# A change to a kernel

A Trainium2 kernel in Tile. Each change is traced through the code before it is run; then its result is given, and at the end why.

## The inputs

From the reference program:

~~~python
kernel_name = 'mk_xattn_ffn_d1_seqx_r4_08d96b'
~~~

The reference program's inputs, by name, type and shape:

~~~text
x: float32 [16, 256, 256]
ctx_1024: float32 [16, 256, 256]
L0_xattn_w_q: float32 [256, 256]
L0_xattn_w_k: float32 [256, 256]
L0_xattn_w_v: float32 [256, 256]
L0_xattn_w_o: float32 [256, 256]
L0_ffn_q_node_w: float32 [15, 256]
L0_ffn_q_node_b: float32 [15]
L0_ffn_q_w1: float32 [16, 256, 64]
L0_ffn_q_b1: float32 [16, 64]
L0_ffn_q_w2: float32 [16, 64, 256]
L0_ffn_q_b2: float32 [16, 256]
L0_ffn_k_node_w: float32 [15, 256]
L0_ffn_k_node_b: float32 [15]
L0_ffn_k_w1: float32 [16, 256, 64]
L0_ffn_k_b1: float32 [16, 64]
L0_ffn_k_w2: float32 [16, 64, 256]
L0_ffn_k_b2: float32 [16, 256]
L0_ffn_v_node_w: float32 [15, 256]
L0_ffn_v_node_b: float32 [15]
L0_ffn_v_w1: float32 [16, 256, 64]
L0_ffn_v_b1: float32 [16, 64]
L0_ffn_v_w2: float32 [16, 64, 256]
L0_ffn_v_b2: float32 [16, 256]
~~~

## The kernel

This version passes the check below.

~~~python
from contextlib import ExitStack
import concourse.bass as bass
import concourse.tile as tile
from concourse import mybir
from concourse.masks import make_identity
from concourse._compat import with_exitstack
FP = mybir.dt.float32
BF = mybir.dt.bfloat16
I32 = mybir.dt.int32
AF = mybir.ActivationFunctionType
ALU = mybir.AluOpType
AX = mybir.AxisListType
P = 128
NB, S, D = 16, 256, 256
T = NB * S
NH, DH = 16, 16
HR = 32
G = P // HR
HCH = NH // G
NF, NL, NN, HW = 3, 16, 15, 64
PB = 2
TP = PB * S
NP = NB // PB
NT = TP // P
DC = D // P
HC = NL * HW // P
NJ = T // P + NL - 1
EPS = 1e-5
MASKED = -1e30
@with_exitstack
def xattn_ffn(ctx: ExitStack, tc: tile.TileContext, x, ctxT, wq, wk, wv, wo,
              node_w, node_b, w1, b1, w2, b2, out):
    nc = tc.nc
    PS = bass.MemoryType.PSUM
    ET = mybir.EngineType
    const = ctx.enter_context(tc.tile_pool(name="const", bufs=1))
    xs = [nc.dram_tensor(f"xs_{f}", (NL * (P + T), D), FP, kind="Internal").ap() for f in range(NF)]
    ys = [nc.dram_tensor(f"ys_{f}", (NJ * P, D), FP, kind="Internal").ap() for f in range(NF)]
    xres = const.tile([P, T // P, D], FP, tag="xres", name="xres")
    ident = const.tile([P, P], FP, tag="ident", name="ident")
    make_identity(nc, ident)
    later = const.tile([P, S], FP, tag="later", name="later")
    nc.gpsimd.memset(later, 0.0)
    nc.gpsimd.affine_select(out=later, in_=later, compare_op=ALU.is_ge, fill=MASKED, base=P,
                            pattern=[[-1, S]], channel_multiplier=1)
    own, first = [], []
    for e in range(2):
        for dst, n, row in ((own, DH, DH * e), (first, 1, DH * (1 - e))):
            t = const.tile([P, 1], FP, tag=f"rows{e}{n}", name=f"rows{e}{n}")
            with tc.tile_pool(name="setup", bufs=1) as pool:
                w = pool.tile([P, G, n], FP, tag=f"w{e}{n}", name=f"w{e}{n}")
                nc.gpsimd.memset(w, 0.0)
                nc.gpsimd.affine_select(out=w, in_=w, compare_op=ALU.not_equal, fill=1.0, base=-row,
                                        pattern=[[-HR, G], [-1, n]], channel_multiplier=1)
                nc.vector.tensor_reduce(t, w.rearrange("p g n -> p (g n)"), AX.X, ALU.add)
            dst.append(t)
    scaled = []
    for e in range(2):
        t = const.tile([P, 1], FP, tag=f"scaled{e}", name=f"scaled{e}")
        nc.vector.tensor_scalar(t, own[e], DH ** -0.5, None, ALU.mult)
        scaled.append(t)
    above = const.tile([P, P], BF, tag="above", name="above")
    nc.gpsimd.memset(above, 1.0)
    nc.gpsimd.affine_select(out=above, in_=above, compare_op=ALU.is_gt, fill=0.0, base=0,
                            pattern=[[1, P]], channel_multiplier=-1)
    every = const.tile([P, P], BF, tag="every", name="every")
    nc.gpsimd.memset(every, 1.0)
    region = const.tile([P, NF, NL], FP, tag="region", name="region")
    nc.gpsimd.iota(region, pattern=[[0, NF], [P + T, NL]], base=P, channel_multiplier=0,
                   allow_small_or_imprecise_dtypes=True)
    number = const.tile([P, 1], FP, tag="number", name="number")
    nc.gpsimd.iota(number, pattern=[[0, 1]], base=0, channel_multiplier=1,
                   allow_small_or_imprecise_dtypes=True)
    leaves = const.tile([P, T // P, NF, NL], BF, tag="leaves", name="leaves")
    dest = const.tile([P, T // P, NF], FP, tag="dest", name="dest")
    dest_i = const.tile([P, T // P, NF], I32, tag="dest_i", name="dest_i")
    ones = const.tile([P, NT * NF, 1], FP, tag="ones", name="ones")
    nc.gpsimd.memset(ones, 1.0)
    parts = const.tile([P, 2 * NT], FP, tag="parts", name="parts")
    nc.gpsimd.memset(parts, -1.0 / D)
    eps = const.tile([P, 2 * NT], FP, tag="eps", name="eps")
    nc.gpsimd.memset(eps, EPS)
    total = const.tile([P, NF * NL], BF, tag="total", name="total")
    nb_sb = const.tile([P, 1], FP, tag="nb", name="nb_sb")
    nc.gpsimd.memset(nb_sb, 0.0)
    for e in range(2):
        nc.gpsimd.dma_start(out=nb_sb[HW * e:HW * e + NF * NN, :], in_=node_b.rearrange("o n -> n o"))
    leafw = ctx.enter_context(tc.tile_pool(name="leafw", bufs=2))
    AFTER = {"reuse_waits": "tile"}
    b1_sb = const.tile([HW, NF, NL // 2, 2], FP, tag="b1", name="b1_sb")
    for e in range(2):
        nc.gpsimd.dma_start(out=b1_sb[:, :, :, e],
                            in_=b1[e * HW:(e + 1) * HW, :].rearrange("h (f c) -> h f c", f=NF))
    w1_sb, w2_sb = {}, {}
    def leaf_weights(f, pool, engine):
        w1_sb[f] = pool.tile([P, DC, NL * HW], FP, tag="w1", name=f"w1_{f}")
        engine.dma_start(out=w1_sb[f], in_=w1[f].rearrange("(c p) n -> p c n", p=P))
        w2_sb[f] = pool.tile([HW + 1, NL, D], FP, tag="w2", name=f"w2_{f}")
        engine.dma_start(out=w2_sb[f][0:HW], in_=w2[f].rearrange("(l h) n -> h l n", h=HW))
        engine.dma_start(out=w2_sb[f][HW:HW + 1], in_=b2[f:f + 1])
    nc.scalar.preload_act_table_set("natural_log_exp_and_others")
    late = ctx.enter_context(tc.tile_pool(name="late", bufs=2))
    def first_stage(stack):
        one = stack.enter_context(tc.tile_pool(name="one", bufs=1))
        two = stack.enter_context(tc.tile_pool(name="two", bufs=2))
        three = stack.enter_context(tc.tile_pool(name="three", bufs=3))
        six = stack.enter_context(tc.tile_pool(name="six", bufs=6))
        ps = stack.enter_context(tc.tile_pool(name="ps_c", bufs=1, space=PS))
        banks = [[ps.tile([P, TP], FP, tag=f"b{i}{g}", name=f"bank{i}{g}") for g in range(G)] for i in range(2)]
        xts, cts = {}, {}
        def load_x(p):
            xts[p] = xres[:, p * NT:(p + 1) * NT, :]
            nc.sync.dma_start(out=xts[p], in_=x[p * TP:(p + 1) * TP, :].rearrange("(t p) d -> p t d", p=P))
        def load_ctx(p):
            cts[p] = two.tile([P, DC, TP], FP, tag="ctx", name=f"ctx_{p}")
            nc.sync.dma_start(out=cts[p], in_=ctxT[:, p * TP:(p + 1) * TP].rearrange("(c p) t -> p c t", p=P))
        load_x(0)
        load_ctx(0)
        def weight(name, src):
            t = one.tile([P, DC, src.shape[1]], FP, tag=name, name=name)
            nc.sync.dma_start(out=t, in_=src.rearrange("(c p) n -> p c n", p=P))
            return t
        wk_sb, wq_sb, wv_sb, wo_sb = (weight(n, w) for n, w in (("wk", wk), ("wq", wq), ("wv", wv), ("wo", wo)))
        nw_sb = one.tile([P, DC, HW], FP, tag="nw", name="nw")
        nc.gpsimd.memset(nw_sb, 0.0)
        nc.sync.dma_start(out=nw_sb[:, :, 0:NF * NN], in_=node_w.rearrange("(c p) n -> p c n", p=P))
        vas, mxs = [], []
        for i in range(2):
            va = one.tile([P, NT, NH, HR], FP, tag=f"va{i}", name=f"va{i}")
            nc.gpsimd.memset(va, 0.0)
            nc.gpsimd.memset(va[:, :, :, DH:DH + 1], 1.0)
            vas.append(va)
            mx = one.tile([P, 2, G, HR], FP, tag=f"mx{i}", name=f"mx{i}")
            nc.gpsimd.memset(mx, 0.0)
            mxs.append(mx)
        spots, used = [banks[0] + banks[1]], [0]
        def bank():
            used[0] += 1
            return spots[0][(used[0] - 1) % len(spots[0])]
        qTs, kTs, aTs, xns, xnTs, gos, ways, sofar = {}, {}, {}, {}, {}, {}, {}, {}
        sums = one.tile([P, 2 * NT], FP, tag="sums", name="sums")
        negm = one.tile([P, 2 * NT], FP, tag="negm", name="negm")
        squares = one.tile([P, 2 * NT], FP, tag="squares", name="squares")
        def add_up(p, tiles):
            for t in tiles:
                junk = two.tile([P, D], BF, tag="junka", name=f"junks_{p}_{t}")
                nc.scalar.activation(junk, xts[p][:, t, :], AF.Identity, accum_out=sums[:, t:t + 1])
        def means(a, b):
            nc.vector.tensor_tensor(negm[:, a:b], sums[:, a:b], parts[:, a:b], ALU.mult)
        def spread(k, p, tiles):
            for t in tiles:
                junk = two.tile([P, D], BF, tag="junka", name=f"junkq_{k}_{p}_{t}")
                nc.scalar.activation(junk, xts[p][:, t, :], AF.Square, bias=negm[:, 4 * k + t:4 * k + t + 1],
                                     accum_out=squares[:, 4 * k + t:4 * k + t + 1])
        scales, logs = {}, {}
        def roots(a, b, name):
            n = b - a
            ve = three.tile([P, 2 * NT], FP, tag="ve", name=f"ve{name}")[:, 0:n]
            nc.vector.scalar_tensor_tensor(ve, squares[:, a:b], 1.0 / D, eps[:, a:b], ALU.mult, ALU.add)
            ln = three.tile([P, 2 * NT], FP, tag="ln", name=f"ln{name}")[:, 0:n]
            nc.scalar.activation(ln, ve, AF.Ln)
            y = three.tile([P, 2 * NT], FP, tag="y0", name=f"y0{name}")[:, 0:n]
            nc.scalar.activation(y, ln, AF.Exp, scale=-0.5)
            logs[0] = ve, y
        def rstd(a, b, name):
            ve, y = logs[0]
            t = three.tile([P, 2 * NT], FP, tag="yt", name=f"yt{name}")[:, 0:b - a]
            nc.vector.tensor_tensor(t, ve, y, ALU.mult)
            nc.vector.scalar_tensor_tensor(t, t, -0.5, y, ALU.mult, ALU.mult)
            rs = two.tile([P, 2 * NT], FP, tag="rs", name=f"rs{name}")
            nc.vector.scalar_tensor_tensor(rs[:, a:b], t, 1.5, y, ALU.add, ALU.mult)
            nm = two.tile([P, 2 * NT], FP, tag="nm", name=f"nm{name}")
            nc.vector.tensor_tensor(nm[:, a:b], negm[:, a:b], rs[:, a:b], ALU.mult)
            scales[0] = rs, nm
        def normalise(k, p, tiles):
            kind = "ab"[k]
            if tiles[0] == 0:
                pool = late if k else one
                xns[kind, p] = pool.tile([P, NT, D], FP, tag="xn" + kind, name=f"xn{kind}{p}")
            rs, nm = scales[0]
            for t in tiles:
                i = 4 * k + t
                nc.gpsimd.tensor_scalar(xns[kind, p][:, t, :], xts[p][:, t, :], rs[:, i:i + 1], nm[:, i:i + 1],
                                        ALU.mult, ALU.add)
        def turn(kind, p, h):
            if h == 0:
                xnTs[kind, p] = one.tile([P, DC, TP], FP, tag="xnT" + kind, name=f"xnT{kind}_{p}")
            pt = bank().rearrange("p (c t) -> p c t", c=DC)
            for c in range(DC):
                for t in range(2):
                    nc.tensor.transpose(pt[:, c, t * P:(t + 1) * P], xns[kind, p][:, 2 * h + t, c * P:(c + 1) * P], ident)
            nc.scalar.copy(xnTs[kind, p][:, :, h * S:(h + 1) * S], pt)
        def project(p, m, w, src, dst, scale, bias):
            pk = bank()
            for d in range(DC):
                nc.tensor.matmul(pk, w[:, d, m * P:(m + 1) * P], src[:, d, :], start=(d == 0), stop=(d == DC - 1))
            for e in range(2):
                nc.scalar.activation(dst[:, 2 * m + e, :], pk, AF.Identity, scale=scale[e], bias=bias[e])
        def queries(p, m):
            if m == 0:
                qTs[p] = two.tile([P, HCH, TP], FP, tag="xqT", name=f"xqT_{p}")
            project(p, m, wq_sb, xnTs["a", p], qTs[p], scaled, (0.0, 0.0))
        def keys(p, m):
            if m == 0:
                kTs[p] = two.tile([P, HCH, TP], FP, tag="xkT", name=f"xkT_{p}")
                aTs[p] = two.tile([P, DC, TP], FP, tag="aT", name=f"aT_{p}")
            project(p, m, wk_sb, cts[p], kTs[p], own, first)
        def values(p, h):
            pv = bank()
            for t in range(2):
                for d in range(DC):
                    at = (2 * h + t) * P
                    nc.tensor.matmul(pv[:, t * D:(t + 1) * D], cts[p][:, d, at:at + P], wv_sb[:, d, :],
                                     start=(d == 0), stop=(d == DC - 1))
            nc.scalar.copy(vas[p % 2][:, 2 * h:2 * h + 2, :, 0:DH], pv.rearrange("p (t h d) -> p t h d", t=2, d=DH))
        def residual(p, h):
            po = bank()
            for t in range(2):
                for d in range(DC):
                    at = (2 * h + t) * P
                    nc.tensor.matmul(po[:, t * D:(t + 1) * D], aTs[p][:, d, at:at + P], wo_sb[:, d, :],
                                     start=(d == 0), stop=(d == DC - 1))
            for t in range(2):
                xt = xts[p][:, 2 * h + t, :]
                nc.vector.tensor_tensor_reduce(xt, po[:, t * D:(t + 1) * D], xt, 1.0, 0.0, ALU.add, ALU.add,
                                               sums[:, NT + 2 * h + t:NT + 2 * h + t + 1])
        turned_nodes, backs = {}, {}
        def nodes(p, a=0, n=NT):
            w = n // 2 * P
            pn = bank()[:, 0:w]
            for d in range(DC):
                for e in range(2):
                    at = a * P + e * w
                    nc.tensor.matmul(pn[HW * e:HW * e + HW], nw_sb[:, d, :], xnTs["b", p][:, d, at:at + w],
                                     start=(d == 0), stop=(d == DC - 1), skip_group_check=True)
            tn = one.tile([P, D], FP, tag="tn", name=f"tn_{p}_{a}")
            nc.scalar.activation(tn[:, 0:w], pn, AF.Identity, bias=nb_sb)
            turned_nodes[p, a] = tn
        def back(p, a=0, n=NT):
            tn = turned_nodes.pop((p, a))
            pt = bank()[:, 0:n * HW].rearrange("p (j r) -> p j r", r=P)
            for j in range(n // 2):
                nc.tensor.transpose(pt[:, j, :], tn[:, j * P:(j + 1) * P], ident)
            gos[p, a] = two.tile([P, NT, NF * NN], FP, tag="go", name=f"go_{p}_{a}")[:, 0:n]
            for e in range(2):
                nc.vector.tensor_scalar(gos[p, a][:, e * n // 2:(e + 1) * n // 2], pt[:, :, HW * e:HW * e + NF * NN], 0.0, None, ALU.is_ge)
        def route(p, a=0, n=NT):
            go = gos.pop((p, a)).rearrange("p t (f n) -> p (t f) n", f=NF)
            way = ones[:, 0:n * NF]
            for k in (1, 2, 4):
                nxt = two.tile([P, NT * NF, k, 2], FP, tag=f"w{2 * k}", name=f"way{2 * k}_{p}_{a}")[:, 0:n * NF]
                way = below(nxt, k, way, go)
            gos[p, a], ways[p, a] = go, way
        def below(nxt, k, way, go):
            nc.vector.tensor_tensor(nxt[:, :, :, 1], way, go[:, :, k - 1:2 * k - 1], ALU.mult)
            nc.vector.tensor_tensor(nxt[:, :, :, 0], way, nxt[:, :, :, 1], ALU.subtract)
            return nxt.rearrange("p t n e -> p t (n e)")
        def arrive(p, a=0, n=NT):
            t0 = p * NT + a
            at = leaves[:, t0:t0 + n].rearrange("p t f l -> p (t f) l")
            below(at.rearrange("p t (k e) -> p t k e", e=2), 8, ways.pop((p, a)), gos.pop((p, a)))
            for t in range(t0, t0 + n + (t0 + n == T // P)):
                sofar[t] = total if t == T // P else six.tile([P, NF * NL], BF, tag="sofar", name=f"sofar_{t}")
                if t == 0:
                    nc.gpsimd.memset(sofar[t], 0.0)
                else:
                    nc.gpsimd.tensor_tensor(sofar[t], sofar[t - 1],
                                            leaves[:, t - 1].rearrange("p f l -> p (f l)"), ALU.add)
        rows = []
        def counts(p, a=0, n=NT):
            t0 = p * NT + a
            pc = bank()[:, 0:n * NF * NL].rearrange("p (t l) -> p t l", t=n)
            for t in range(n):
                nc.tensor.matmul(pc[:, t, :], above, leaves[:, t0 + t].rearrange("p f l -> p (f l)"),
                                 start=True, stop=False)
                nc.tensor.matmul(pc[:, t, :], every, sofar[t0 + t], start=False, stop=True)
            rk = two.tile([P, NT, NF * NL], FP, tag="rk", name=f"rk_{t0}")[:, 0:n]
            nc.vector.tensor_tensor(rk, pc, region.rearrange("p f l -> p (f l)").unsqueeze(1)
                                    .to_broadcast([P, n, NF * NL]), ALU.add)
            rw = rk.rearrange("p t (f l) -> p (t f) l", f=NF)
            nc.vector.tensor_tensor(rw, rw, leaves[:, t0:t0 + n].rearrange("p t f l -> p (t f) l"), ALU.mult)
            nc.vector.tensor_reduce(dest[:, t0:t0 + n].rearrange("p t f -> p (t f)"), rw, AX.X, ALU.add)
            nc.vector.tensor_tensor(dest_i[:, t0:t0 + n], dest[:, t0:t0 + n], dest[:, t0:t0 + n], ALU.max)
            rows.extend((f, t0 + t, xns["b", p][:, a + t, :]) for f in range(NF) for t in range(n))
            rows.sort(key=lambda r: r[0] if r[1] >= (NP - 2) * NT else -1)
        scatters, ending = {f: [] for f in range(NF)}, [False]
        zero = one.tile([P, D], FP, tag="tn", name="zero")
        nc.gpsimd.memset(zero, 0.0)
        def zeros():
            for f in range(NF):
                z = nc.gpsimd.dma_start(out=xs[f].rearrange("(l r) d -> r l d", l=NL)[0:P],
                                        in_=zero.unsqueeze(1).to_broadcast([P, NL, D]))
                tc.add_to_no_dep_group(f"xs_{f}", z.ins)
                scatters[f].append(z)
        def send(n):
            if ending[0]:
                n = min(n, sum(f == 0 or t < (NP - 2) * NT for f, t, _ in rows))
            for f, t, row in rows[:n]:
                s = nc.gpsimd.indirect_dma_start(
                    out=xs[f], out_offset=bass.IndirectOffsetOnAxis(ap=dest_i[:, t, f:f + 1], axis=0),
                    in_=row, in_offset=None)
                if scatters[f]:
                    tc.declare_no_dep(s.ins, group=f"xs_{f}", reason="each token has a row of its own")
                tc.add_to_no_dep_group(f"xs_{f}", s.ins)
                scatters[f].append(s)
            del rows[:n]
        at2, probabilities = {}, {}
        def maxima(bk, p, b, c):
            q, k = qTs[p][:, c, b * S:(b + 1) * S], kTs[p][:, c, b * S:(b + 1) * S]
            for qt in range(2):
                for g in range(G):
                    r = slice(HR * g, HR * g + HR)
                    nc.tensor.matmul(bk[g][:, qt * P:(2 * qt + 1) * P], q[r, qt * P:(qt + 1) * P],
                                     k[r, 0:(qt + 1) * P], start=True, stop=True)
            h = DH * (1 - c % 2)
            for g in range(G):
                for qt in range(2):
                    n = (qt + 1) * P
                    junk = two.tile([P, S], BF, tag="junk", name=f"junk_{p}_{b}_{c}_{qt}_{g}")
                    nc.vector.tensor_tensor_reduce(junk[:, 0:n], bk[g][:, qt * P:qt * P + n], later[:, S - n:], -1.0,
                                                   -MASKED, ALU.add, ALU.min, mxs[c % 2][:, qt, g, h:h + 1])
        def turn_max(bk, p, b, c):
            pm = bk[2][:, 0:S]
            for qt in range(2):
                nc.tensor.transpose(pm[:, qt * P:(qt + 1) * P], mxs[c % 2][:, qt].rearrange("p h r -> p (h r)"), ident)
            q = qTs[p][:, c, b * S:(b + 1) * S]
            nc.vector.tensor_tensor(q, pm, q, ALU.add)
        def probs(bk, p, b, c):
            q, k = qTs[p][:, c, b * S:(b + 1) * S], kTs[p][:, c, b * S:(b + 1) * S]
            for kt in range(2):
                for g in range(G):
                    r = slice(HR * g, HR * g + HR)
                    nc.tensor.matmul(bk[g][:, 0:3 * P].rearrange("p (k n) -> p k n", n=P)[:, kt:3 - kt:2 - kt, :],
                                     k[r, kt * P:(kt + 1) * P], q[r, kt * P:], start=True, stop=True)
            pT = two.tile([P, G, 3, P], FP, tag="pT", name=f"pT_{p}_{b}_{c}")
            pf = pT.rearrange("p g k n -> p g (k n)")
            for g in range(G):
                nc.scalar.activation(pf[:, g, :], bk[g][:, 0:3 * P], AF.Exp)
            probabilities[p, b, c] = pT
        def causal(p, b, c):
            pf = probabilities[p, b, c].rearrange("p g k n -> p g (k n)")
            nc.gpsimd.affine_select(out=pf[:, :, 0:S], in_=pf[:, :, 0:S], compare_op=ALU.is_ge, fill=0.0, base=0,
                                    pattern=[[0, G], [0, 2], [1, P]], channel_multiplier=-1)
        def weighted(bk, p, b, c):
            pT = probabilities.pop((p, b, c))
            av = bk[0][:, 0:S]
            for kt in range(2):
                for g in range(G):
                    r = slice(HR * g, HR * g + HR)
                    nc.tensor.matmul(av[r, kt * P:], vas[p % 2][:, 2 * b + kt, 8 * (c // 2) + 2 * g + c % 2, :],
                                     pT[:, g, kt:3 - kt:2 - kt, :],
                                     start=(kt == 0), stop=(kt == 1), skip_group_check=True)
            tv = two.tile([P, S // HR, HR], FP, tag="tv", name=f"tv_{p}_{b}_{c}")
            nc.vector.transpose(tv.rearrange("p n r -> p (n r)"), av)
            rd = three.tile([P, S // HR], FP, tag="rd", name=f"rd_{p}_{b}_{c}")
            nc.vector.reciprocal(rd, tv[:, :, DH])
            m, e = divmod(c, 2)
            if e == 0:
                at2[b, m] = two.tile([P, S // HR, 2, DH], FP, tag="at2", name=f"at2_{p}_{b}_{m}")
            a = at2[b, m]
            nc.gpsimd.tensor_tensor(a[:, :, e, :], tv[:, :, 0:DH],
                                    rd.unsqueeze(2).to_broadcast([P, S // HR, DH]), ALU.mult)
        def turned_back(p, b, c):
            m, e = divmod(c, 2)
            if e == 1:
                nc.vector.transpose(aTs[p][:, m, b * S:(b + 1) * S], at2[b, m].rearrange("p n e d -> p (n e d)"))
        STEPS = PB * HCH
        last = NP - 1
        def beside(p, s):
            nxt, far, prev, old = p + 1, p + 2, p - 1, p - 2
            plan = {i: ([], [], []) for i in range(STEPS)}
            def put(i, where, f, *args):
                plan[i][where].append(lambda: f(*args))
            def norm(i, k, q, tiles, name):
                a, b = 4 * k + tiles[0], 4 * k + tiles[-1] + 1
                put(i, 2, means, a, b)
                put(i, 2, spread, k, q, tiles)
                put(i, 2, roots, a, b, name)
                put(i, 2, rstd, a, b, name)
                put(i, 2, normalise, k, q, tiles)
            if p > last:
                if s == 0:
                    put(0, 0, turn, "b", last, 0)
                    put(0, 0, nodes, last, 0, 2)
                    put(0, 1, back, last, 0, 2)
                    put(0, 2, route, last, 0, 2)
                    put(0, 2, arrive, last, 0, 2)
                else:
                    put(1, 1, residual, last, 1)
                    put(1, 1, counts, last, 0, 2)
                    norm(1, 1, last, (2, 3), "half1")
                    put(1, 2, turn, "b", last, 1)
                    put(1, 2, nodes, last, 2, 2)
                    put(1, 2, back, last, 2, 2)
                    put(1, 2, route, last, 2, 2)
                    put(1, 2, arrive, last, 2, 2)
                    put(1, 2, counts, last, 2, 2)
                return plan[s]
            if p == last:
                put(0, 0, residual, prev, 0)
                put(0, 0, route, old)
                put(0, 0, arrive, old)
                put(1, 0, counts, old)
                put(1, 2, means, NT, NT + 2)
                put(1, 2, spread, 1, prev, (0, 1))
                put(2, 0, residual, prev, 1)
                put(2, 2, means, NT + 2, 2 * NT)
                put(2, 2, spread, 1, prev, (2, 3))
                put(3, 0, roots, NT, 2 * NT, "last")
                put(3, 2, rstd, NT, 2 * NT, "last")
                put(3, 2, normalise, 1, prev, range(NT))
                put(4, 1, turn, "b", prev, 0)
                put(4, 2, turn, "b", prev, 1)
                put(5, 0, nodes, prev)
                put(5, 1, back, prev)
                put(6, 0, route, prev)
                put(6, 0, arrive, prev)
                put(6, 0, residual, last, 0)
                put(6, 1, counts, prev)
                put(6, 2, means, NT, NT + 2)
                put(6, 2, spread, 1, last, (0, 1))
                put(7, 0, roots, NT, NT + 2, "half0")
                put(7, 2, rstd, NT, NT + 2, "half0")
                put(7, 2, normalise, 1, last, (0, 1))
                return plan[s]
            for i in range(2):
                put(3 * i, 0, queries, nxt, i)
                put(4 + i, 0, keys, nxt, i)
            if old >= 0:
                put(0, 0, route, old)
                put(1, 0, arrive, old)
                put(3, 0, counts, old)
            ahead = p + 3
            if far < NP:
                put(0, 2, load_ctx, far)
                put(4, 1, turn, "a", far, 0)
                put(5, 1, turn, "a", far, 1)
            if p == 0:
                put(0, 2, load_x, 3)
                put(0, 2, add_up, 2, range(NT))
                norm(1, 0, 2, range(NT), "2")
                put(2, 2, add_up, 3, range(NT))
                put(3, 2, means, 0, NT)
                put(3, 2, spread, 0, 3, range(NT))
            elif ahead < NP:
                put(0, 2, means, 0, NT)
                put(0, 2, spread, 0, ahead, (0, 1))
                put(1, 2, spread, 0, ahead, (2, 3))
            if prev >= 0:
                put(1, 0, residual, prev, 0)
                put(2, 0, residual, prev, 1)
                put(2, 2, means, NT, 2 * NT)
                put(2, 2, spread, 1, prev, range(NT))
            first, end = 0 if ahead < NP else NT, 2 * NT if prev >= 0 else NT
            if first < end:
                at = 3 if p else 4
                plan[at][0].insert(0, lambda: roots(first, end, f"{p}"))
                put(at + 1, 0, rstd, first, end, f"{p}")
            if ahead + 1 < NP:
                put(4, 2, load_x, ahead + 1)
            for i in range(2):
                tiles = (2 * i, 2 * i + 1)
                if prev >= 0:
                    put(4 + i, 2, normalise, 1, prev, tiles)
                    put(5 + i, 1, turn, "b", prev, i)
                if ahead < NP:
                    put(6 + i, 2, normalise, 0, ahead, tiles)
                if ahead + 1 < NP:
                    put(6 + i, 2, add_up, ahead + 1, tiles)
                put(6 + i, 0, values, nxt, i)
            if prev >= 0:
                plan[7][0].insert(0, lambda: nodes(prev))
                put(7, 1, back, prev)
            return plan[s]
        LATER = {2: lambda: leaf_weights(0, leafw, nc.gpsimd), 12: lambda: leaf_weights(1, leafw, nc.gpsimd), 6: zeros}
        for f in (load_x, load_ctx):
            f(1)
        load_x(2)
        for p in range(2):
            add_up(p, range(NT))
            means(0, NT)
            spread(0, p, range(NT))
            roots(0, NT, f"start{p}")
            rstd(0, NT, f"start{p}")
            normalise(0, p, range(NT))
            for h in range(2 - 2 * p):
                keys(0, h)
            for h in range(2):
                turn("a", p, h)
            for h in range(2 - 2 * p):
                queries(0, h)
            for h in range(2 - 2 * p):
                values(0, h)
        groups = [(p, b, c) for p in range(NP) for b in range(PB) for c in range(HCH)]
        n = len(groups)
        for i in range(n + 2):
            now, before = banks[i % 2], banks[1 - i % 2]
            spots[0], used[0] = [now[1], now[3]], 0
            lists = beside(*divmod(i, STEPS))
            if i < n:
                maxima(now, *groups[i])
            if 0 <= i - 1 < n:
                probs(before, *groups[i - 1])
                causal(*groups[i - 1])
                if i % STEPS < 4 or i >= n - 2 * STEPS:
                    send(1)
            ending[0] = i >= n - 1
            if i in LATER:
                LATER[i]()
            if 0 <= i - 2 < n:
                weighted(now, *groups[i - 2])
                send(1)
            for f in lists[0]:
                f()
            if i < n:
                turn_max(now, *groups[i])
            if 0 <= i - 2 < n:
                turned_back(*groups[i - 2])
            for f in lists[1] + lists[2]:
                f()
        def finish():
            send(len(rows))
            ending[0] = False
            return scatters, lambda: send(1)
        return finish
    def tables(pool, psum):
        shape = [P, NF, NL]
        pt = psum.tile([P, NF * NL], FP, tag="x", name="ptot")
        nc.tensor.matmul(pt, every, total, start=True, stop=True)
        tot = pool.tile(shape, FP, tag="tot", name="tot")
        nc.vector.tensor_copy(tot.rearrange("p f l -> p (f l)"), pt)
        cnt = pool.tile(shape, I32, tag="cnt", name="cnt")
        nc.vector.tensor_scalar(cnt, tot, float(P - 1), None, ALU.add)
        nc.vector.tensor_scalar(cnt, cnt, 7, None, ALU.logical_shift_right)
        n = pool.tile(shape, FP, tag="n", name="n")
        nc.vector.tensor_copy(n, cnt)
        ends = [n]
        for i, s in enumerate((1, 2, 4, 8)):
            e = pool.tile(shape, FP, tag=f"e{i}", name=f"e{i}")
            nc.vector.tensor_copy(e[:, :, 0:s], ends[-1][:, :, 0:s])
            nc.vector.tensor_tensor(e[:, :, s:], ends[-1][:, :, s:], ends[-1][:, :, :NL - s], ALU.add)
            ends.append(e)
        end = ends[-1]
        shift = pool.tile(shape, FP, tag="shift", name="shift")
        nc.vector.scalar_tensor_tensor(shift, end, float(P), tot, ALU.mult, ALU.subtract)
        nc.vector.tensor_tensor(shift, shift, region, ALU.subtract)
        past = pool.tile([P, NF, NL + 1], FP, tag="past", name="past")
        nc.vector.memset(past[:, :, 0:1], 1.0)
        nc.vector.tensor_scalar(past[:, :, 1:], end, number, None, ALU.is_le)
        tab = pool.tile([P, 2, NF], FP, tag="tab", name="tab")
        nc.vector.tensor_reduce(tab[:, 0, :], past[:, :, 1:], AX.X, ALU.add)
        nc.vector.tensor_scalar(tab[:, 0, :], tab[:, 0, :], float(NL - 1), None, ALU.min)
        begin = pool.tile(shape, FP, tag="begin", name="begin")
        nc.vector.scalar_tensor_tensor(begin, number.to_broadcast([P, NF * NL]).rearrange("p (f l) -> p f l", l=NL),
                                       float(P), shift, ALU.mult, ALU.subtract)
        mine = pool.tile(shape, FP, tag="mine", name="mine")
        nc.vector.tensor_tensor(mine, past[:, :, 0:NL], past[:, :, 1:], ALU.subtract)
        nc.vector.tensor_tensor(begin, begin, mine, ALU.mult)
        nc.vector.tensor_reduce(tab[:, 1, :], begin, AX.X, ALU.add)
        pr = psum.tile([1, 2 * NF, P // 2], FP, tag="h", name="prow")
        for i in range(2 * NF):
            nc.tensor.matmul(pr[:, i, :], tab[:, i // NF, i % NF:i % NF + 1], ident[:, 0:P // 2],
                             start=True, stop=True)
        row = pool.tile([1, 2 * NF, P // 2], I32, tag="row", name="row")
        nc.vector.tensor_copy(row, pr)
        return row, shift
    def second_stage(stack, scatters, send_one):
        one = stack.enter_context(tc.tile_pool(name="f_one", bufs=1, **AFTER))
        three = stack.enter_context(tc.tile_pool(name="f_three", bufs=3, **AFTER))
        ten = stack.enter_context(tc.tile_pool(name="f_ten", bufs=10, **AFTER))
        ps = stack.enter_context(tc.tile_pool(name="ps_f", bufs=2, space=PS, **AFTER))
        leaf_weights(2, one, nc.sync)
        NBUF = 4
        ws1 = [one.tile([P, DC, P], FP, tag=f"ws1_{i}", name=f"ws1_{i}") for i in range(NBUF)]
        ws2 = [one.tile([HW + 1, D], FP, tag=f"ws2_{i}", name=f"ws2_{i}") for i in range(NBUF)]
        hT = [one.tile([HW + 1, P], FP, tag=f"hT_{i}", name=f"hT_{i}") for i in range(NBUF)]
        for i in range(NBUF):
            nc.vector.memset(ws1[i], 0.0)
            nc.vector.memset(hT[i][HW:, :], 1.0)
        row, shift = tables(one, ps)
        spot_i = const.tile([P, NF, T // P], I32, tag="spot_i", name="spot_i")
        spot_of.append(spot_i)
        def spots(f):
            own = one.tile([P, T // P, NL], FP, tag="own", name=f"own_{f}")
            nc.gpsimd.tensor_tensor(own, leaves[:, :, f, :],
                                    shift[:, f, :].unsqueeze(1).to_broadcast([P, T // P, NL]), ALU.mult)
            spot = one.tile([P, T // P], FP, tag="spot", name=f"spot_{f}")
            nc.vector.tensor_reduce(spot, own, AX.X, ALU.add)
            nc.vector.tensor_tensor(spot_i[:, f, :], spot, dest[:, :, f], ALU.add)
        why = "worked out on chip from counts, and clamped"
        work = [(f, j) for f in range(NF) for j in range(NJ)]
        xTs, ys_ps = {}, {}
        def fetch(i):
            f, j = work[i]
            at = nc.values_load(row[0:1, NF + f, j:j + 1], engines=[ET.SP], min_val=0, max_val=NL * (P + T) - P,
                                skip_runtime_bounds_check_because=why)
            xt = ten.tile([P, D], FP, tag="xt", name=f"xt_{f}_{j}")
            ld = nc.sync.dma_start(out=xt, in_=xs[f][bass.ds(at, P), :])
            for s in scatters[f]:
                tc.add_manual_dep(ld.ins, s.ins.name, mybir.DependencyInfo(
                    mybir.DependencyClass.Sync, mybir.DependencyReason.DATA), reason="any token may be read")
            return xt
        def staged(i):
            f, j = work[i]
            leaf = nc.values_load(row[0:1, f, j:j + 1], engines=[ET.Pool, ET.DVE], min_val=0, max_val=NL - 1,
                                  skip_runtime_bounds_check_because=why)
            w = w1_sb[f].rearrange("p c (l h) -> p c l h", h=HW)
            nc.gpsimd.tensor_copy(ws1[i % NBUF][:, :, 0:HW], w[:, :, bass.ds(leaf, 1), :].rearrange("p c l h -> p c (l h)"))
            nc.vector.tensor_copy(ws2[i % NBUF], w2_sb[f][:, bass.ds(leaf, 1), :].rearrange("h l d -> h (l d)"))
        def turn(i, xt):
            if i % 2 == 0:
                xTs[i // 2] = ps.tile([P, 2, DC, P], FP, tag="x", name=f"px_{i}")
            pt = xTs[i // 2]
            for c in range(DC):
                nc.tensor.transpose(pt[:, i % 2, c, :], xt[:, c * P:(c + 1) * P], ident)
            if i % 2 or i == len(work) - 1:
                n = i % 2 + 1
                xT = three.tile([P, 2, DC, P], FP, tag="xT", name=f"xT_{i}")
                nc.scalar.copy(xT[:, 0:n], pt[:, 0:n])
                xTs[i // 2] = xT
        def layer1(i):
            ph = ps.tile([P, P], FP, tag="h", name=f"ph_{i}")
            w = ws1[i % NBUF]
            for c in range(DC):
                nc.tensor.matmul(ph, w[:, c, :], xTs[i // 2][:, i % 2, c, :], start=(c == 0), stop=(c == DC - 1))
            f, j = work[i]
            leaf = nc.values_load(row[0:1, f, j:j + 1], engines=[ET.Activation], min_val=0, max_val=NL - 1,
                                  skip_runtime_bounds_check_because=why)
            nc.scalar.activation(hT[i % NBUF][0:HW], ph[0:HW], AF.Relu,
                                 bias=b1_sb[:, f].rearrange("h c e -> h (c e)")[:, bass.ds(leaf, 1)])
        def layer2(i):
            f, j = work[i]
            if j % 2 == 0:
                ys_ps[f, j // 2] = ps.tile([P, 2, D], FP, tag="y", name=f"py_{f}_{j}")
            py = ys_ps[f, j // 2]
            nc.tensor.matmul(py[:, j % 2, :], hT[i % NBUF], ws2[i % NBUF], start=True, stop=True)
            if j % 2 or j == NJ - 1:
                n = j % 2 + 1
                y = three.tile([P, 2, D], FP, tag="y", name=f"y_{f}_{j}")
                nc.vector.tensor_copy(y[:, 0:n], py[:, 0:n])
                j0 = j - j % 2
                nc.sync.dma_start(out=ys[f][j0 * P:(j + 1) * P, :].rearrange("(t p) d -> p t d", p=P), in_=y[:, 0:n])
        fetched = {i: fetch(i) for i in range(6)}
        for i in range(len(work) + 4):
            if i + 6 < len(work):
                fetched[i + 6] = fetch(i + 6)
            if 4 <= i < 40 and i % 2 == 0:
                send_one()
            if i in (NJ, NJ + 4, NJ + 8):
                spots((i - NJ) // 4)
            if i < len(work):
                staged(i)
                turn(i, fetched.pop(i))
            if 0 <= i - 2 < len(work):
                layer1(i - 2)
            if 0 <= i - 3 < len(work):
                layer2(i - 3)
            yield
        return
    def gathers(pool):
        def one(f, t, bufs):
            g = pool.tile([P, D], FP, tag=f"g{f}", bufs=bufs, name=f"g_{f}_{t}")
            nc.gpsimd.indirect_dma_start(
                out=g, out_offset=None, in_=ys[f],
                in_offset=bass.IndirectOffsetOnAxis(ap=spot_of[0][:, f, t:t + 1], axis=0))
            got[f, t] = g
        AHEAD = 6
        for b in range(NB + AHEAD):
            if b < NB:
                for f in range(2):
                    for t in (2 * b, 2 * b + 1):
                        one(f, t, 2 * AHEAD + 4)
                        yield f
            if b >= AHEAD:
                for t in (2 * (b - AHEAD), 2 * (b - AHEAD) + 1):
                    one(2, t, 6)
                    yield 2
    def third_stage(stack, rest):
        two = stack.enter_context(tc.tile_pool(name="a_two", bufs=2, **AFTER))
        three = stack.enter_context(tc.tile_pool(name="a_three", bufs=3, **AFTER))
        ps = stack.enter_context(tc.tile_pool(name="ps_a", bufs=2, space=PS, **AFTER))
        def wanted(f, t):
            while (f, t) not in got:
                next(rest)
            return got.pop((f, t))
        def turn(b, f):
            pt = ps.tile([P, DC, S], FP, tag="t", name=f"pt_{f}_{b}")
            for i in range(2):
                g = wanted(f, 2 * b + i)
                for c in range(DC):
                    nc.tensor.transpose(pt[:, c, i * P:(i + 1) * P], g[:, c * P:(c + 1) * P], ident)
            tT = two.tile([P, DC, S], FP, tag=f"T{f}", name=f"T_{f}_{b}")
            (nc.scalar.copy if f else nc.vector.tensor_copy)(tT, pt)
            return tT
        def probs(b, qt, qT, kT):
            pz = ps.tile([P, S], FP, tag="z", name=f"pz_{b}_{qt}")
            for d in range(DC):
                nc.tensor.matmul(pz, qT[:, d, qt * P:(qt + 1) * P], kT[:, d, :],
                                 start=(d == 0), stop=(d == DC - 1))
            mx = three.tile([P, 1], FP, tag="fmx", name=f"fmx_{b}_{qt}")
            nc.vector.tensor_reduce(mx, pz, AX.X, ALU.max)
            nc.vector.tensor_scalar(mx, mx, -D ** -0.5, None, ALU.mult)
            pr = three.tile([P, S], FP, tag="pr", name=f"pr_{b}_{qt}")
            den = three.tile([P, 1], FP, tag="den", name=f"den_{b}_{qt}")
            nc.scalar.activation(pr, pz, AF.Exp, bias=mx, scale=D ** -0.5, accum_out=den)
            rd = three.tile([P, 1], FP, tag="frd", name=f"frd_{b}_{qt}")
            nc.vector.reciprocal(rd, den)
            return pr, rd
        def turned(b, qt, pr):
            pt = ps.tile([P, 2, P], FP, tag="u", name=f"ptf_{b}_{qt}")
            for kt in range(2):
                nc.tensor.transpose(pt[:, kt, :], pr[:, kt * P:(kt + 1) * P], ident)
            pT = two.tile([P, 2, P], FP, tag="fpT", name=f"fpT_{b}_{qt}")
            nc.scalar.copy(pT, pt)
            return pT
        def result(b, qt, pT, rd, v):
            t = 2 * b + qt
            po = ps.tile([P, D], FP, tag="o", name=f"po3_{t}")
            for kt in range(2):
                nc.tensor.matmul(po, pT[:, kt, :], v[kt], start=(kt == 0), stop=(kt == 1))
            ot = three.tile([P, D], FP, tag="ot", name=f"ot_{t}")
            nc.vector.scalar_tensor_tensor(ot, po, rd, xres[:, t, :], ALU.mult, ALU.add)
            nc.sync.dma_start(out=out[t * P:(t + 1) * P, :], in_=ot)
        n = 2 * NB
        made, pTs, turns, vs = {}, {}, {0: (turn(0, 0), turn(0, 1))}, {}
        for i in range(n + 2):
            b, qt = divmod(i, 2)
            if i < n:
                made[i] = probs(b, qt, *turns[b])
                if b + 1 < NB:
                    turns.setdefault(b + 1, []).append(turn(b + 1, qt))
            if 0 < i <= n:
                pTs[i - 1] = turned(*divmod(i - 1, 2), made[i - 1][0])
            if i > 1:
                b, qt = divmod(i - 2, 2)
                if qt == 0:
                    vs[b] = [wanted(2, 2 * b + kt) for kt in range(2)]
                result(b, qt, pTs.pop(i - 2), made.pop(i - 2)[1], vs[b])
    spot_of, got = [], {}
    with ExitStack() as stack:
        with tc.manual_schedule(engines={ET.PE, ET.DVE, ET.Activation, ET.Pool}):
            finish = first_stage(stack)
        scatters, send_one = finish()
    pool = ctx.enter_context(tc.tile_pool(name="gather", bufs=2, **AFTER))
    rest = gathers(pool)
    with ExitStack() as stack:
        with tc.manual_schedule(engines={ET.PE, ET.DVE, ET.Pool}):
            steps = second_stage(stack, scatters, send_one)
            for i, _ in enumerate(steps):
                if i >= 2 * NJ + 8 and i % 2 == 0:
                    next(rest)
    with tc.manual_schedule(engines={ET.PE}):
        third_stage(ctx, rest)
def kernel(**inputs):
    import numpy as np
    import concourse.bacc as bacc
    from concourse.bass_utils import run_bass_kernel_spmd
    def laid(a):
        return np.ascontiguousarray(np.asarray(a))
    f = [{n: np.asarray(inputs[f"L0_ffn_{k}_{n}"]) for n in
          ("node_w", "node_b", "w1", "b1", "w2", "b2")} for k in "qkv"]
    arrays = {
        "x": laid(np.asarray(inputs["x"]).reshape(T, D)),
        "ctxT": laid(np.asarray(inputs["ctx_1024"]).reshape(T, D).T),
        "wq": laid(np.asarray(inputs["L0_xattn_w_q"]).T),
        "wk": laid(np.asarray(inputs["L0_xattn_w_k"]).T),
        "wv": laid(np.asarray(inputs["L0_xattn_w_v"]).T),
        "wo": laid(np.asarray(inputs["L0_xattn_w_o"]).T),
        "node_w": laid(np.concatenate([w["node_w"] for w in f]).T),
        "node_b": laid(np.concatenate([w["node_b"] for w in f])[None]),
        "w1": laid(np.stack([w["w1"].transpose(1, 0, 2).reshape(D, NL * HW) for w in f])),
        "b1": laid(np.stack([w["b1"].reshape(HC, P) for w in f]).reshape(NF * HC, P).T),
        "w2": laid(np.stack([w["w2"].reshape(NL * HW, D) for w in f])),
        "b2": laid(np.stack([w["b2"] for w in f])),
    }
    nc = bacc.Bacc("TRN2", target_bir_lowering=False, num_devices=1)
    args = [nc.dram_tensor(f"in_{n}", a.shape, mybir.dt.from_np(a.dtype), kind="ExternalInput").ap()
            for n, a in arrays.items()]
    args.append(nc.dram_tensor("out", (T, D), FP, kind="ExternalOutput").ap())
    with tile.TileContext(nc) as tc:
        xattn_ffn(tc, *args)
    r = run_bass_kernel_spmd(nc, [{f"in_{n}": a for n, a in arrays.items()}], core_ids=[0])
    return np.asarray(r.results[0]["out"]).reshape(NB, S, D)
~~~

## The check

Each version is built for the chip and then run in the instruction-level simulator with its race detector on. The run must end, and the outputs must be finite and agree with the reference within bounds. A version can fail by a data race, a semaphore race, a deadlock, NaN or inf, wrong values, a read of memory that it has not written, or a refusal by the build. The simulator fills memory that was never written with NaN and refuses most reads of bytes that still belong to an earlier tile. Tile gives a tile its slot at its first write; tiles of one tag take their slots in the order in which the code first writes them, while other ready work may be reordered; a deadlock over slots is found when the kernel is built.

## Change 1, to the kernel above

~~~diff
--- before.py
+++ after.py
@@ -244,21 +244,20 @@
             gos[p, a] = two.tile([P, NT, NF * NN], FP, tag="go", name=f"go_{p}_{a}")[:, 0:n]
             for e in range(2):
                 nc.vector.tensor_scalar(gos[p, a][:, e * n // 2:(e + 1) * n // 2], pt[:, :, HW * e:HW * e + NF * NN], 0.0, None, ALU.is_ge)
-        def route(p, a=0, n=NT):
-            go = gos.pop((p, a)).rearrange("p t (f n) -> p (t f) n", f=NF)
-            way = ones[:, 0:n * NF]
-            for k in (1, 2, 4):
-                nxt = two.tile([P, NT * NF, k, 2], FP, tag=f"w{2 * k}", name=f"way{2 * k}_{p}_{a}")[:, 0:n * NF]
-                way = below(nxt, k, way, go)
-            gos[p, a], ways[p, a] = go, way
-        def below(nxt, k, way, go):
-            nc.vector.tensor_tensor(nxt[:, :, :, 1], way, go[:, :, k - 1:2 * k - 1], ALU.mult)
-            nc.vector.tensor_tensor(nxt[:, :, :, 0], way, nxt[:, :, :, 1], ALU.subtract)
-            return nxt.rearrange("p t n e -> p t (n e)")
-        def arrive(p, a=0, n=NT):
+        def route(p, levels, a=0, n=NT):
             t0 = p * NT + a
-            at = leaves[:, t0:t0 + n].rearrange("p t f l -> p (t f) l")
-            below(at.rearrange("p t (k e) -> p t k e", e=2), 8, ways.pop((p, a)), gos.pop((p, a)))
+            go = gos[p, a].rearrange("p t (f n) -> p (t f) n", f=NF)
+            for k in levels:
+                if k == 8:
+                    nxt = leaves[:, t0:t0 + n].rearrange("p t f (k e) -> p (t f) k e", e=2)
+                else:
+                    nxt = two.tile([P, NT * NF, k, 2], FP, tag=f"w{2 * k}", name=f"way{2 * k}_{p}_{a}")[:, 0:n * NF]
+                way = ways.pop((p, a)) if k > 1 else ones[:, 0:n * NF]
+                nc.vector.tensor_tensor(nxt[:, :, :, 1], way, go[:, :, k - 1:2 * k - 1], ALU.mult)
+                nc.vector.tensor_tensor(nxt[:, :, :, 0], way, nxt[:, :, :, 1], ALU.subtract)
+                ways[p, a] = nxt.rearrange("p t n e -> p t (n e)")
+        def add_leaves(p, a=0, n=NT):
+            t0 = p * NT + a
             for t in range(t0, t0 + n + (t0 + n == T // P)):
                 sofar[t] = total if t == T // P else six.tile([P, NF * NL], BF, tag="sofar", name=f"sofar_{t}")
                 if t == 0:
@@ -267,6 +266,7 @@
                     nc.gpsimd.tensor_tensor(sofar[t], sofar[t - 1],
                                             leaves[:, t - 1].rearrange("p f l -> p (f l)"), ALU.add)
         rows = []
+        ranks = {}
         def counts(p, a=0, n=NT):
             t0 = p * NT + a
             pc = bank()[:, 0:n * NF * NL].rearrange("p (t l) -> p t l", t=n)
@@ -279,7 +279,10 @@
                                     .to_broadcast([P, n, NF * NL]), ALU.add)
             rw = rk.rearrange("p t (f l) -> p (t f) l", f=NF)
             nc.vector.tensor_tensor(rw, rw, leaves[:, t0:t0 + n].rearrange("p t f l -> p (t f) l"), ALU.mult)
-            nc.vector.tensor_reduce(dest[:, t0:t0 + n].rearrange("p t f -> p (t f)"), rw, AX.X, ALU.add)
+            ranks[p, a] = rw
+        def places(p, a=0, n=NT):
+            t0 = p * NT + a
+            nc.vector.tensor_reduce(dest[:, t0:t0 + n].rearrange("p t f -> p (t f)"), ranks.pop((p, a)), AX.X, ALU.add)
             nc.vector.tensor_tensor(dest_i[:, t0:t0 + n], dest[:, t0:t0 + n], dest[:, t0:t0 + n], ALU.max)
             rows.extend((f, t0 + t, xns["b", p][:, a + t, :]) for f in range(NF) for t in range(n))
             rows.sort(key=lambda r: r[0] if r[1] >= (NP - 2) * NT else -1)
@@ -383,24 +386,27 @@
                     put(0, 0, turn, "b", last, 0)
                     put(0, 0, nodes, last, 0, 2)
                     put(0, 1, back, last, 0, 2)
-                    put(0, 2, route, last, 0, 2)
-                    put(0, 2, arrive, last, 0, 2)
+                    put(0, 2, route, last, (1, 2, 4, 8), 0, 2)
+                    put(0, 2, add_leaves, last, 0, 2)
                 else:
                     put(1, 1, residual, last, 1)
                     put(1, 1, counts, last, 0, 2)
+                    put(1, 1, places, last, 0, 2)
                     norm(1, 1, last, (2, 3), "half1")
                     put(1, 2, turn, "b", last, 1)
                     put(1, 2, nodes, last, 2, 2)
                     put(1, 2, back, last, 2, 2)
-                    put(1, 2, route, last, 2, 2)
-                    put(1, 2, arrive, last, 2, 2)
+                    put(1, 2, route, last, (1, 2, 4, 8), 2, 2)
+                    put(1, 2, add_leaves, last, 2, 2)
                     put(1, 2, counts, last, 2, 2)
+                    put(1, 2, places, last, 2, 2)
                 return plan[s]
             if p == last:
                 put(0, 0, residual, prev, 0)
-                put(0, 0, route, old)
-                put(0, 0, arrive, old)
+                put(0, 0, route, old, (4, 8))
+                put(0, 2, add_leaves, old)
                 put(1, 0, counts, old)
+                put(1, 0, places, old)
                 put(1, 2, means, NT, NT + 2)
                 put(1, 2, spread, 1, prev, (0, 1))
                 put(2, 0, residual, prev, 1)
@@ -413,10 +419,12 @@
                 put(4, 2, turn, "b", prev, 1)
                 put(5, 0, nodes, prev)
                 put(5, 1, back, prev)
-                put(6, 0, route, prev)
-                put(6, 0, arrive, prev)
+                put(5, 2, route, prev, (1, 2))
                 put(6, 0, residual, last, 0)
+                put(6, 0, route, prev, (4, 8))
+                put(6, 0, add_leaves, prev)
                 put(6, 1, counts, prev)
+                put(6, 1, places, prev)
                 put(6, 2, means, NT, NT + 2)
                 put(6, 2, spread, 1, last, (0, 1))
                 put(7, 0, roots, NT, NT + 2, "half0")
@@ -426,15 +434,13 @@
             for i in range(2):
                 put(3 * i, 0, queries, nxt, i)
                 put(4 + i, 0, keys, nxt, i)
-            if old >= 0:
-                put(0, 0, route, old)
-                put(1, 0, arrive, old)
-                put(3, 0, counts, old)
+                put(6 + i, 0, values, nxt, i)
             ahead = p + 3
             if far < NP:
                 put(0, 2, load_ctx, far)
-                put(4, 1, turn, "a", far, 0)
-                put(5, 1, turn, "a", far, 1)
+                at = 3 if p else 4
+                put(at, 1, turn, "a", far, 0)
+                put(at + 1, 1, turn, "a", far, 1)
             if p == 0:
                 put(0, 2, load_x, 3)
                 put(0, 2, add_up, 2, range(NT))
@@ -446,31 +452,36 @@
                 put(0, 2, means, 0, NT)
                 put(0, 2, spread, 0, ahead, (0, 1))
                 put(1, 2, spread, 0, ahead, (2, 3))
+            if ahead + 1 < NP:
+                put(4, 2, load_x, ahead + 1)
+            start, end = 0 if ahead < NP else NT, 2 * NT if prev >= 0 else NT
+            if start < end:
+                at = 3 if p else 4
+                plan[at][0].insert(0, lambda: roots(start, end, f"{p}"))
+                put(at + 1, 0, rstd, start, end, f"{p}")
+            for i in range(2):
+                tiles = (2 * i, 2 * i + 1)
+                if ahead < NP:
+                    put(6 + i, 2, normalise, 0, ahead, tiles)
+                if ahead + 1 < NP:
+                    put(6 + i, 2, add_up, ahead + 1, tiles)
             if prev >= 0:
                 put(1, 0, residual, prev, 0)
                 put(2, 0, residual, prev, 1)
                 put(2, 2, means, NT, 2 * NT)
                 put(2, 2, spread, 1, prev, range(NT))
-            first, end = 0 if ahead < NP else NT, 2 * NT if prev >= 0 else NT
-            if first < end:
-                at = 3 if p else 4
-                plan[at][0].insert(0, lambda: roots(first, end, f"{p}"))
-                put(at + 1, 0, rstd, first, end, f"{p}")
-            if ahead + 1 < NP:
-                put(4, 2, load_x, ahead + 1)
-            for i in range(2):
-                tiles = (2 * i, 2 * i + 1)
-                if prev >= 0:
-                    put(4 + i, 2, normalise, 1, prev, tiles)
-                    put(5 + i, 1, turn, "b", prev, i)
-                if ahead < NP:
-                    put(6 + i, 2, normalise, 0, ahead, tiles)
-                if ahead + 1 < NP:
-                    put(6 + i, 2, add_up, ahead + 1, tiles)
-                put(6 + i, 0, values, nxt, i)
-            if prev >= 0:
-                plan[7][0].insert(0, lambda: nodes(prev))
-                put(7, 1, back, prev)
+                put(4, 2, normalise, 1, prev, range(NT))
+                put(5, 1, turn, "b", prev, 0)
+                put(5, 1, turn, "b", prev, 1)
+                plan[6][0].insert(0, lambda: nodes(prev))
+                put(6, 1, back, prev)
+                put(7, 0, route, prev, (1, 2))
+            if old >= 0:
+                put(0, 0, route, old, (4,))
+                put(0, 2, route, old, (8,))
+                put(0, 2, add_leaves, old)
+                put(3, 0, counts, old)
+                put(3, 2, places, old)
             return plan[s]
         LATER = {2: lambda: leaf_weights(0, leafw, nc.gpsimd), 12: lambda: leaf_weights(1, leafw, nc.gpsimd), 6: zeros}
         for f in (load_x, load_ctx):
@@ -495,7 +506,7 @@
         n = len(groups)
         for i in range(n + 2):
             now, before = banks[i % 2], banks[1 - i % 2]
-            spots[0], used[0] = [now[1], now[3]], 0
+            spots[0], used[0] = [now[1], now[3], now[0]], 0
             lists = beside(*divmod(i, STEPS))
             if i < n:
                 maxima(now, *groups[i])
~~~

### Trace

1. The diff in order.
 - `route`, `below` and `arrive` become `route(p, levels, a, n)` and `add_leaves`. Tags `go`, `w2`, `w4`, `w8`, the tile `leaves` and tag `sofar` are touched.
 - `counts` is split: the final reduce, `dest_i` and `rows` move to `places`, with `rw` carried in `ranks`.
 - The plan for `p > last` gets the new names.
 - The plan for `p == last` puts levels (4, 8) of `old` at step 0, levels (1, 2) of `prev` at step 5 and (4, 8) at step 6.
 - In the general plan `values` is listed earlier and `turn "a"` moves to steps 3 and 4 for p > 0. `first` becomes `start`. `normalise` of kind b covers all four tiles at step 4, both `turn "b"` calls are at step 5, `nodes` and `back` at 6, and `route` is spread over steps 7 and 0.
 - `spots[0]` gains `now[0]` as a third PSUM bank.

2. Do the level chains meet their inputs? For k = 1, `way = ones[:, 0:n * NF]` has shape [128, 12, 1], and `nxt[:, :, :, 1]` is [128, 12, 1]. After k = 1 the view in `ways` has width 2; k = 2 reads `go[:, :, 1:3]` and leaves 4; k = 4 reads 3:7 and leaves 8; k = 8 reads 7:15. That matches NN = 15. For k = 8 the view `"p t f (k e) -> p (t f) k e"` over `leaves[:, t0:t0 + n]` merges adjacent contiguous dims and is [128, 12, 8, 2]. The half groups, n = 2, give 6 rows. Each level writes both halves of its tile before the next reads. The operands stay on VectorE in SBUF, one fp32 or bf16 output as in the removed `below`. The `ways` entry left after k = 8 is never read.

3. Is every level run once, in order, per pair? With NP = 8, pair 0 gets (1, 2) at p = 1 step 7, then (4,) and (8,) at p = 2 step 0, lists 0 and 2. Pair 3 gets them at p = 4 step 7 and p = 5 step 0. Pair 5 gets (1, 2) at p = 6 step 7 and (4, 8) at p = 7 step 0. Pair 6 gets (1, 2) at step 5 list 2, after `back` in list 1, and (4, 8) at step 6. Pair 7 runs all four levels in two halves. `gos[p, a]` is set by `back` earlier in each case, and is no longer popped, which only keeps a Python name. At most one `go` and one `w4` are carried between periods, against two slots.

4. Is `add_leaves` behind level 8? At step 0 list 2 `route(old, (8,))` is put before it. At p = 7 level 8 is in list 0 and `add_leaves(old)` in list 2; at step 6 `route` precedes it in list 0. `counts` follows at step 3, step 1 and step 6 list 1. Tag `sofar` has six slots: four tiles are made per pair, each reads its predecessor, and the previous pair's `counts` has already been issued, so the two surplus slots hold the predecessor. The last pair makes two, then two plus `total`. No slot waits on a later reader.

5. Can the kind b tiles exhaust `late`, with two slots? `places(old)` extends `rows` by 12 at step 3 list 2. Sends come before the lists in each step, so moving from list 0 to list 2 loses none. Pair 0 has rows at p = 2 step 3; steps 4 to 7 send 4, and p = 3 steps 0 to 3 send 8, making 12. At p = 3 step 4 `normalise(1, 2, ...)` takes the slot of pair 0, all sent. At the end, pair 4 sends 8 in p = 6 steps 4 to 7 and 4 in p = 7 steps 0 and 1, before step 3 needs its slot. Pair 5 enters at step 1, and steps 2 to 7 send 12 before step 7's lists allocate pair 7. The sort key -1 keeps pair 5 ahead of pair 6. No cycle.

6. Does the earlier `turn "a"` overwrite something? `xnTa` has one slot. `queries(nxt, 1)` reads the old tile at step 3 list 0, and `turn("a", far, 0)` is at step 3 list 1, so the reader is earlier in program order. At p = 0 it is step 4. Its source, pair p + 2, was normalised at steps 6 and 7 of p - 1, or at step 1 for p = 0. The next `normalise(0, ahead)` at step 6 comes after both turns, so the one `xna` slot is free.

7. Kind b chain at p = 1 to 6: residual steps 1 and 2, means and spread at 2 list 2, `roots` inserted at 3, `rstd` at 4 list 0, normalise at 4 list 2, turns at 5 list 1, `nodes` first in step 6 list 0. `xnTb` has one slot; the previous pair's `nodes` ran a period earlier. `tn` has one slot, shared with `zero`: `zeros` runs at i = 6, and the first `tn` write is now i = 14, still later. `values` at steps 6 and 7 writes `vas[nxt % 2]`, last read by `weighted` at step 1.

8. Does renaming `first` reach `keys`? The removed `first` was local to `beside`; `keys` uses the outer list. `start` and `end` are bound per call of `beside`, so the lambda sees the right values. At p = 5 and 6 `start` = NT, and only columns 4 to 8 of `rs` are read.

9. Can the third bank clobber a live value? In step i, `maxima` fills `now[0]` to `now[3]` and its reduces follow at once. `weighted` writes `now[0][:, 0:S]` and issues `nc.vector.transpose(..., av)` before `lists[0]` begins. A `bank()` call that reaches `now[0]` is then a later writer of the same tile, so it waits for that read. `turn_max` uses `now[2]`, which is not in the list. `probs` in this step uses the other four banks. Step i + 1 runs `probs` on these banks after every list reader has been issued.

10. Could a `first_mm` in `now[0]` break an open group? The Trainium skill's PSUM page says the clear covers the bank and the quadrants written. `weighted` closes its groups with kt = 1 before the lists, and each helper closes its own before the next `bank()` call. `nodes` interleaves two groups, on partitions 0 to 63 and 64 to 127, so on disjoint quadrants. Engine overlap in one bank is ordered by the tile's dependencies, since all uses go through the same `banks` tile.

11. `ranks` holds a view of `rk`, two slots, from list 0 to list 2 of one step, with one `counts` in between at most. In the tail each `places` follows its own `counts` with the same key. `dest_i` is written before `rows` are sent.

12. No fault was found. The riskiest new access is the use of `now[0]` by `bank()`; the transpose of `av` issued inside `weighted` before `lists[0]` closes it. The tightest count is pair 5's 12 sends in steps 2 to 7, before step 7's lists allocate pair 7, which still holds. The forecast is a pass.

Verdict before the run: it passes the check (chance of passing: 90 in 100).

### Result

The version passed the check.

## Why change 1 passed

A near version deadlocked:

~~~text
DeadlockException: Deadlock detected!
Tile ctx_4_1497 (needed by I-1498, InstDMACopy from kernel.py::116) is waiting for a slot of tag 'ctx' of pool 'two' (bufs=2); all of that tag's slots are held by ctx_2_361, ctx_3_917.
Tile xnTa_3_985 (needed by I-990, InstTensorCopy from kernel.py::192) is waiting for a slot of tag 'xnTa' of pool 'one' (bufs=1); all of that tag's slots are held by xnTa_2_643.
If the tiles on a line above must be live at the same time, raise bufs= for their tag or give some of them another tag.
  line 791, in kernel: with tile.TileContext(nc) as tc:
~~~

From that version to this one:

~~~diff
--- before.py
+++ after.py
@@ -439,5 +439,5 @@
             if far < NP:
                 put(0, 2, load_ctx, far)
-                at = 1 if p else 4
+                at = 3 if p else 4
                 put(at, 1, turn, "a", far, 0)
                 put(at + 1, 1, turn, "a", far, 1)
~~~

The easiest place to break was the early reuse of tag `xnTa`, one slot in pool `one` (`bufs=1`). At p = 1, `turn("a", far, 0)` makes `xnTa_3` while `xnTa_2` still has a reader: `put(3 * i, 0, queries, nxt, i)` issues `queries(2, 1)` at step 3, list 0. The line `at = 3 if p else 4` puts the turn at step 3, list 1, after that last reader.

The near version had `at = 1 if p else 4`, so the turn was issued at step 1, between `queries(2, 0)` and `queries(2, 1)`. Its message fits: `xnTa_3` waits for a slot held by `xnTa_2`, at an InstTensorCopy, likely `nc.scalar.copy` in `turn`. The stage runs under `tc.manual_schedule` with PE and Activation listed, so the copy keeps its place ahead of the work that leads to the release. The line for `ctx_4` is likely a consequence: `ctx_2` is read by `keys` and `values` of pair 2 at steps 4 to 7 of the same period, behind the stall.

The rule, from the code and the message: where `tc.manual_schedule` keeps the write ahead of the work that leads to the release, a new tile of a one-slot tag must be first written after the last reader of the old one is issued.

The trace in hindsight. The forecast was right. Step 6 decided it: it names `queries(nxt, 1)` at step 3 list 0 and the turn at list 1, the exact order that the near version broke. Step 8 has a false index: "only columns 4 to 8 of `rs` are read". `i = 4 * k + t` with k = 1 and t from 0 to 3 gives columns 4 to 7. The counts of 12 sends in step 5 hold on recount: 4 + 8, 8 + 4, and 2 in each of steps 2 to 7. Step 12 ranks `now[0]` riskiest, whereas the observed near failure was over `xnTa`; the pass settles both in this check, and the chip was not run. No step rested on left-out lines.

To carry over. When a step of a hand-ordered schedule is moved earlier, find the last reader of the old tile in each one-slot tag that the step writes, and check that the reader is still issued before the new first write.
